# A change to a kernel

A Trainium2 kernel in raw Bass. Each change is traced through the code before it is run; then its result is given, and at the end why.

## The inputs

From the reference program:

~~~python
kernel_name = 'mk_gps_d2_gnn_r8_1a3e74'
~~~

The reference program's inputs, by name, type and shape:

~~~text
x: float32 [6250, 256]
src: int32 [200000]
dst: int32 [200000]
edge_weight: float32 [200000]
L0_gnn_Wq: float32 [256, 25]
L0_gnn_bq: float32 [25]
L0_gnn_Wk: float32 [256, 25]
L0_gnn_bk: float32 [25]
L0_mix_Wqkv: float32 [768, 256]
L0_mix_ln1_g: float32 [256]
L0_mix_ln1_b: float32 [256]
L0_mix_W1: float32 [256, 256]
L0_mix_b1: float32 [256]
L0_mix_W2: float32 [256, 256]
L0_mix_b2: float32 [256]
L0_mix_ln2_g: float32 [256]
L0_mix_ln2_b: float32 [256]
L0_ffn_attention_mask: float32 [8, 1, 1, 512]
L0_ffn_wr: float32 [256, 1]
L0_ffn_br: float32 [1]
L0_ffn_w1: float32 [256, 1024]
L0_ffn_b1: float32 [1024]
L0_ffn_w2: float32 [1024, 256]
L0_ffn_b2: float32 [256]
L1_gnn_W: float32 [256, 256]
L1_gnn_b: float32 [256]
L1_mix_Wq: float32 [256, 256]
L1_mix_Wk: float32 [256, 256]
L1_mix_Wv: float32 [256, 256]
L1_mix_Wm: float32 [256, 256]
L1_mix_W1: float32 [512, 512]
L1_mix_W2: float32 [512, 256]
L1_mix_g1: float32 [256]
L1_mix_b1: float32 [256]
L1_mix_g2: float32 [256]
L1_mix_b2: float32 [256]
L1_ffn_Wr: float32 [256, 8]
L1_ffn_br: float32 [8]
L1_ffn_W1: float32 [8, 256, 512]
L1_ffn_b1: float32 [8, 512]
L1_ffn_W2: float32 [8, 512, 256]
L1_ffn_b2: float32 [8, 256]
L1_ffn_gamma: float32 [256]
L1_ffn_beta: float32 [256]
~~~

## The kernel

This version passes the check below. Parts that the changes do not touch are left out, as marked.

~~~python
import concourse.bass as bass
from concourse import mybir
from contextlib import ExitStack
import numpy as np
F32 = mybir.dt.float32
I32 = mybir.dt.int32
BF16 = mybir.dt.bfloat16
U16 = mybir.dt.uint16
ALU = mybir.AluOpType
ACT = mybir.ActivationFunctionType
AX = mybir.AxisListType
P = 128
N, D, E = 6250, 256, 200000
KF = D // P
B = 125
# ... lines 16 to 19 left out
SUB = 4
G = P * SUB
NG = -(-E // G)
EP = NG * G
EC = EP // P
NS = NG + NB - 1
RING = 8
# ... lines 27 to 74 left out
def gps_kernel(nc, A, out):
# ... lines 76 to 93 left out
    def pb(c, name, shape=(P, 512), dt=F32):
        return c.enter_context(nc.psum_tensor(name, list(shape), dt))
# ... lines 96 to 104 left out
    with ctx:
# ... lines 106 to 121 left out
        X = sb(ctx, "X", [B, NB, D])
        room = sb(ctx, "room", [P, NB, D])
        U = room[0:B, :, :]
# ... lines 125 to 141 left out
        def own_room(p, n, after=False):
# ... lines 143 to 193 left out
        def sort_edges():
            names = ("dst", "src")
            with ExitStack() as c:
# ... lines 197 to 223 left out
                ps = [pb(c, f"head_ps_{n}") for n in names]
                ps2 = [pb(c, f"head_ps2_{n}") for n in names]
                ps3 = [pb(c, f"head_ps3_{n}") for n in names]
                psF = pb(c, "head_psF")
# ... lines 228 to 233 left out
                with nc.Block() as block:
# ... lines 235 to 282 left out
                    def _(dve):
# ... lines 284 to 316 left out
                        def bounds(which):
                            dve.wait_ge(cum_done[which], 1)
                            st(dve.tensor_scalar(bndi[:, :], ps2[which][0:NB, 0:1], 1.0 / G, 0.5 - 0.5 / G, ALU.mult, ALU.add))
# ... lines 320 to 505 left out
        def turn_rows(pe, psT, src, k):
            for f in range(KF):
                for b in range(CH):
                    at = (f * CH + b) * B
                    last = pe.transpose(psT[:, at:at + B], src(k, b)[:, f * P:(f + 1) * P], ident[0:B, 0:B])
# ... lines 511 to 515 left out
        def kv_sums(pe, psA, k_sb, v_sb, k):
            for f in range(KF):
                for b in range(CH):
                    last = pe.matmul(psA[:, f * (P + 1):(f + 1) * (P + 1)], k_sb[:, b, f * P:(f + 1) * P], v_sb[:, b * KF + f, :],
                                     start=(k == 0 and b == 0 and f == 0), stop=(k == NC - 1 and b == CH - 1 and f == KF - 1))
            return last
        def kv_blocks(dve, kvd, psA):
            for f in range(KF):
                for h in range(HH):
                    r, at = slice(h * HD, (h + 1) * HD), f * (P + 1)
                    dve.tensor_copy(kvd[r, f, h * HD:(h + 1) * HD], psA[r, at + h * HD:at + (h + 1) * HD])
                    last = dve.tensor_copy(kvd[r, f, P + h:P + h + 1], psA[r, at + P:at + P + 1])
# ... lines 528 to 554 left out
        def first_layer(edge, turns, batches):
            with ExitStack() as c:
# ... lines 557 to 575 left out
                bank = [pb(c, f"a_bank{i}") for i in range(8)]
                psT, psK, psV, psQ, psKT, psA = bank[0:6]
                psR, psM, psT2, psH, psY = bank[1], bank[2:4], bank[4], bank[6], [bank[7], bank[5]]
                psB = bank[6]
# ... lines 580 to 583 left out
                setup, turned, xT_done, k_mm, v_mm, qk_mm, a_mm, low_done, e_done, v_done, qk_done, k_done = (
                    sem("a_" + x) for x in ("setup", "turned", "xT", "k_mm", "v_mm", "qk_mm", "a_mm", "low", "e", "v", "qk", "k"))
# ... lines 586 to 591 left out
                with nc.Block() as block:
# ... lines 593 to 606 left out
                    def _(pe):
                        def turn(k):
                            pe.wait_ge(xT_done, k)
                            turn_rows(pe, psT, xn_rows, k).then_inc(turned, 1)
                        def sums(k):
                            pe.wait_ge(k_done, k + 1)
                            pe.wait_ge(v_done, k + 1)
                            kv_sums(pe, psA, k_sb[:, k % 2, :, :], v_sb[:, k % 2, :, :], k).then_inc(a_mm, 1)
                        pe.wait_ge(loaded, n_loads)
                        pe.wait_ge(setup, 3)
                        for j in range(KF):
                            for f in range(KF):
                                last = pe.matmul(psB[:, j:j + 1], w1[:, f, j * P:(j + 1) * P], o1[:, f:f + 1], start=(f == 0), stop=(f == KF - 1))
# ... lines 620 to 622 left out
                        for k in range(NC):
# ... lines 624 to 636 left out
                            pe.wait_ge(qk_done, 3 * k)
# ... lines 638 to 652 left out
                        turn_rows(pe, psT, xn_rows, 0).then_inc(turned, 1)
                        pe.wait_ge(rows_free, 1)
                        for t in range(NC + 1):
# ... lines 656 to 663 left out
                            if t + 1 < NC:
                                turn_rows(pe, psT, xn_rows, t + 1).then_inc(turned, 1)
# ... lines 666 to 699 left out
                    def _(act):
# ... lines 701 to 720 left out
                        act.wait_ge(turned, 1)
                        act.activation(xT[:, :, :].rearrange("p f t -> p (f t)"), psT[:, 0:KF * TOK], ACT.Copy).then_inc(xT_done, 1)
# ... lines 723 to 726 left out
                        for k in range(NC):
# ... lines 728 to 740 left out
                            if k + 1 < NC:
                                act.wait_ge(turned, k + 2)
                                act.activation(xT[:, :, :].rearrange("p f t -> p (f t)"), psT[:, 0:KF * TOK], ACT.Copy).then_inc(xT_done, 1)
                            q = psQ[0:B, 0:64 * CH].rearrange("p (b n) -> p b n", b=CH)
                            act.activation(q_all[:, k * CH:(k + 1) * CH, :], q[:, :, 0:SMALL], ACT.Tanh).then_inc(qk_done, 1)
                            act.activation(k_all[:, k * CH:(k + 1) * CH, :], q[:, :, SMALL:2 * SMALL], ACT.Copy).then_inc(qk_done, 1)
                            act.activation(edge["kT"][:, k * CH:(k + 1) * CH, :], psKT[:, 0:TOK].rearrange("p (b n) -> p b n", b=CH),
                                           ACT.Identity, bias=bk[:, 0:1]).then_inc(qk_done, 1)
                        act.wait_ge(qk_done, 3 * NC)
                        act.dma_start(rows(table0)[:, :, D:D + SMALL], q_all[:, :, :]).then_inc(stored, 16)
                        spill(len(batches) - 1)
                        act.wait_ge(turned, NC + 1)
                        act.wait_ge(qk_mm, NC)
                        act.activation(xT[:, :, :].rearrange("p f t -> p (f t)"), psT[:, 0:KF * TOK], ACT.Copy).then_inc(xT_done, 1)
                        act.wait_ge(rows_free, 1)
                        for t in range(NC + 1):
# ... lines 757 to 762 left out
                            if t + 1 < NC:
                                act.wait_ge(turned, NC + t + 2)
                                act.activation(xT[:, :, :].rearrange("p f t -> p (f t)"), psT[:, 0:KF * TOK], ACT.Copy).then_inc(xT_done, 1)
# ... lines 766 to 781 left out
                    def _(dve):
# ... lines 783 to 802 left out
                        st.mark(dve.tensor_tensor(b1[:, :], b1[:, :], psB[:, 0:KF], ALU.add))
# ... lines 804 to 823 left out
                        st(kv_blocks(dve, kvd, psA))
                        dve.wait_ge(qk_done, 3 * NC)
# ... lines 826 to 876 left out
        def second_layer(edge_l, turns, batches):
            BITS = 16
            with ExitStack() as c:
# ... lines 880 to 940 left out
                bank = [pb(c, f"b_bank{i}") for i in range(8)]
                psT = bank[0]
                psH, psY = bank[1:3], bank[3]
                ps = bank[4]
                psK, psV, psW, psA = bank[5], bank[6], bank[7], bank[4]
# ... lines 946 to 948 left out
                turned, xT_done, h_mm, h_done, y_mm, fin, norm_x, xn_done, pos_own, pos_done, stored = (
                    sem("b_" + x) for x in ("turned", "xT", "h_mm", "h", "y_mm", "fin", "norm_x", "xn", "pos_own", "positions", "stored"))
# ... lines 951 to 965 left out
                with nc.Block() as block:
# ... lines 967 to 981 left out
                    def _(pe):
# ... lines 983 to 990 left out
                        turn_rows(pe, psT, xn_rows, 0).then_inc(turned, 1)
# ... lines 992 to 999 left out
                        for k in range(NC):
# ... lines 1001 to 1007 left out
                            if k + 1 < NC:
                                turn_rows(pe, psT, xn_rows, k + 1).then_inc(turned, 1)
# ... lines 1010 to 1019 left out
                        def sums(k):
                            pe.wait_ge(k_done, k + 1)
                            pe.wait_ge(v_done, k + 1)
                            kv_sums(pe, psA, k_sb[:, k % 2, :, :], v_sb[:, k % 2, :, :], k).then_inc(a_mm, 1)
                        pe.wait_ge(xT_done, NC)
                        pe.wait_ge(xn_done, 1)
                        turn_rows(pe, psT, xn_rows, 0).then_inc(turned, 1)
                        for k in range(NC):
# ... lines 1028 to 1035 left out
                            if k + 1 < NC:
                                pe.wait_ge(xn_done, k + 2)
                                turn_rows(pe, psT, xn_rows, k + 1).then_inc(turned, 1)
# ... lines 1039 to 1043 left out
                        turn_rows(pe, psT, xn_rows, 0).then_inc(turned, 1)
                        for t in range(NC + 2):
# ... lines 1046 to 1053 left out
                            if t >= 2:
# ... lines 1055 to 1058 left out
                                turn_rows(pe, psT, lambda k, b: mrow[:, b, :], t).then_inc(turned3, 1)
                            if 1 <= t <= NC:
# ... lines 1061 to 1065 left out
                                turn_rows(pe, psT, lambda k, b: u[:, b, :], t).then_inc(turned2, 1)
# ... lines 1067 to 1086 left out
                            if t + 1 < NC:
                                if t:
                                    pe.wait_ge(uT_done, t)
                                turn_rows(pe, psT, xn_rows, t + 1).then_inc(turned, 1)
# ... lines 1091 to 1109 left out
                    def _(act):
# ... lines 1111 to 1129 left out
                        act.wait_ge(turned, 1)
                        act.wait_ge(sel_done, 1)
                        act.activation(flat(xT), psT[:, 0:KF * TOK], ACT.Copy).then_inc(xT_done, 1)
                        for k in range(NC):
# ... lines 1134 to 1138 left out
                            if k + 1 < NC:
                                act.wait_ge(turned, k + 2)
                                act.activation(flat(xT), psT[:, 0:KF * TOK], ACT.Copy).then_inc(xT_done, 1)
# ... lines 1142 to 1145 left out
                        act.wait_ge(turned, NC + 1)
                        act.wait_ge(h_mm, 8 * NC)
                        act.activation(flat(xT), psT[:, 0:KF * TOK], ACT.Copy).then_inc(xT_done, 1)
                        normed_rows(NC - 1)
                        for k in range(NC):
# ... lines 1151 to 1163 left out
                            if k + 1 < NC:
                                act.wait_ge(turned, NC + k + 2)
                                act.activation(flat(xT), psT[:, 0:KF * TOK], ACT.Copy).then_inc(xT_done, 1)
# ... lines 1167 to 1169 left out
                        act.wait_ge(turned, 2 * NC + 1)
                        act.activation(flat(xR[:, 0, :, :]), psT[:, 0:KF * TOK], ACT.Copy).then_inc(xT_done, 1)
                        for t in range(NC + 2):
# ... lines 1173 to 1185 left out
                            if t >= 2:
                                act.wait_ge(turned3, t - 1)
                                act.wait_ge(r_mm, 2 * (t - 2))
                                act.activation(flat(mT), psT[:, 0:KF * TOK], ACT.Copy).then_inc(mT_done, 1)
                            if 1 <= t <= NC:
                                act.wait_ge(turned2, t)
                                act.wait_ge(g_mm, t - 1)
                                act.activation(flat(uT), psT[:, 0:KF * TOK], ACT.Copy).then_inc(uT_done, 1)
# ... lines 1194 to 1204 left out
                            if t + 1 < NC:
                                act.wait_ge(turned, 2 * NC + t + 2)
                                if t >= 3:
                                    act.wait_ge(r_mm, 2 * (t - 2))
                                act.activation(flat(xR[:, (t + 1) % 4, :, :]), psT[:, 0:KF * TOK], ACT.Copy).then_inc(xT_done, 1)
# ... lines 1210 to 1212 left out
                    def _(dve):
# ... lines 1214 to 1336 left out
                        st(kv_blocks(dve, kvd, psA))
# ... lines 1338 to 1410 left out
        def transposed(c, name, srcs):
# ... lines 1412 to 1414 left out
            psT = [pb(c, f"{name}_psT{i}") for i in range(n_src)]
            staged, turned, xT_done = (sem(name + x) for x in ("_staged", "_turned", "_xT"))
            def stage_rows(act, k):
                for i, src in enumerate(srcs):
                    act.wait_ge(turned, k)
                    act.activation(stage[:, i, :, :], src[0:B, bass.ds(k * CH, CH), :], ACT.Copy).then_inc(staged, 1)
            def turn(pe, k):
                pe.wait_ge(staged, k * n_src + n_src)
                for i in range(n_src):
                    for f in range(KF):
                        for b in range(CH):
                            at = (f * CH + b) * B
                            last = pe.transpose(psT[i][:, at:at + B], stage[:, i, b, f * P:(f + 1) * P], ident[0:B, 0:B])
                last.then_inc(turned, 1)
# ... lines 1429 to 1439 left out
            def act_chunks(act, rest):
                def chunk(k, end):
                    act.wait_ge(turned, k + 1)
                    for i in range(n_src):
                        act.activation(xT[:, i * KF:(i + 1) * KF, :].rearrange("p f t -> p (f t)"),
                                       psT[i][:, 0:KF * TOK], ACT.Copy).then_inc(xT_done, 1)
# ... lines 1446 to 1453 left out
        def mlp(name, srcs, experts, width, func, per, final, setup, extra, store):
            nk, nf = KF * len(srcs), width // P
            with ExitStack() as c:
# ... lines 1457 to 1463 left out
                psH = [pb(c, f"{name}_psH{i}") for i in range(2)]
                psY = [pb(c, f"{name}_psY{e}") for e in range(len(experts))]
# ... lines 1466 to 1531 left out
        def edge_walk(name, which, table, width, rec_t, rec_free):
# ... lines 1533 to 1538 left out
            group_ready = [sem(f"{name}_group{s}") for s in range(RING)]
            rec_ready = [sem(f"{name}_rec{s}") for s in range(RING)]
            got = [pool_dma_sem(f"{name}_got{s}") for s in range(RING)]
            arrived, used, settled = (sem(f"{name}_{x}") for x in ("arrived", "used", "settled"))
            def each_group(eng, body):
                for s in range(RING):
                    body(0, s)
                with loop(eng, T - 1) as u:
                    for s in range(RING):
                        body(u + 1, s)
                for s in range(NG - T * RING):
                    body(T, s)
            def load_records(eng, g, dst, ready):
                eng.dma_start(dst.rearrange("p s w -> p (s w)"),
                              rec_v[bass.ds(g, 1), :, :].rearrange("g p w -> (g p) w")).then_inc(ready, 16)
            def sp_part(sp):
                def arrive(t, s):
                    sp.wait_ge(got[s], t * (16 * SUB) + 16 * SUB)
                    sp.sem_inc(arrived, 1)
                def body(t, s):
                    load_records(sp, t * RING + s, rec_g[:, s, :, :], group_ready[s])
                    if near(t, s, -LAG):
                        arrive(*near(t, s, -LAG))
                each_group(sp, body)
                for g in range(NG - LAG, NG):
                    arrive(g // RING, g % RING)
            def pool_part(pool):
                def body(t, s):
                    pool.wait_ge(group_ready[s], t * 16 + 16)
                    if not (isinstance(t, int) and t == 0):
                        n = pool.value_load(first_step[which][0:1, bass.ds((t - 1) * RING + s + 1, 1)], min_val=1, max_val=NS)
                        pool.wait_ge(used, n)
                    settle(pool, cell[0:1, 0:1], settled, t * RING + s)
                    for j in range(SUB):
                        pool.indirect_dma_start(out=rows_t[:, s, j, :], out_offset=None, in_=table,
                                                in_offset=bass.IndirectOffsetOnAxis(ap=rec_g[:, s, j, 1:2].bitcast(I32), axis=0)).then_inc(got[s], 16)
                each_group(pool, body)
            def group_of(eng, x):
                return eng.value_load(step_grp[which][0:1, bass.ds(x, 1)], min_val=0, max_val=NG - 1)
            def step_records(act, t, s):
                g = group_of(act, step(t, s))
                act.wait_ge(rec_free[s], t)
                load_records(act, g, rec_t[:, s, :, :], rec_ready[s])
            def slot_of(g):
                return bass.ds(g % RING, 1)
            return rows_t, rec_ready, arrived, used, sp_part, pool_part, group_of, step_records, slot_of
        def each_step(eng, steps, per, body):
            T = NS // RING
            for s in range(RING):
                body(0, s)
            with loop(eng, T - 2, steps, per) as u:
                for s in range(RING):
                    body(u + 1, s)
            for s in range(RING):
                body(T - 1, s)
        def step(t, s):
            return t * RING + s
        def near(t, s, n):
            if isinstance(t, int) and not 0 <= t * RING + s + n < NS:
                return None
            return t + (s + n) // RING, (s + n) % RING
        def begins(t, s, n=1):
            return isinstance(t, int) and t * RING + s < n
        def edge_softmax(edge):
            name, W = "gat", D + SMALL
            kT, m, l = edge["kT"], edge["m"], edge["l"]
            SC = 1.0 / float(np.sqrt(SMALL))
            with ExitStack() as c:
                rec_t = sb(c, name + "_rec", [P, RING, SUB, RW])
                lf = sb(c, name + "_lf", [P, RING, SUB])
                lk = sb(c, name + "_lk", [P, RING, SUB], BF16)
                kTs = sb(c, name + "_kTs", [P, 2, B])
                free = RING * SUB * W
                def room_for(p, n):
                    nonlocal free
                    free += 2 * n
                    return XN[0:p, :, :].rearrange("p b d -> p (b d)")[:, free - 2 * n:free].rearrange("p (a n) -> p a n", a=2)
                qT, S, pT = room_for(P, P), room_for(B, G), room_for(B, G)
                q_rows = room_for(P, SUB * PAD)
                pE = sb(c, name + "_pE", [P, 2, SUB * B])
# ... lines 1619 to 1627 stand in the diff
                added = [sem(f"{name}_added{i}") for i in range(2)]
                near_done = [sem(f"{name}_near{s}") for s in range(RING)]
                turned = [sem(f"{name}_turned{s}") for s in range(RING)]
                rows_t, rec_ready, arrived, used, sp_part, pool_part, group_of, step_records, slot_of = edge_walk(
                    name, 0, table0, W, rec_t, near_done)
                with nc.Block() as block:
                    @block.sync
                    def _(sp):
                        sp_part(sp)
                    @block.gpsimd
                    def _(pool):
                        pool_part(pool)
                    @block.tensor
                    def _(pe):
                        def turn(t, s):
                            x = step(t, s)
                            pe.wait_ge(q_ready, x + 1)
                            pe.wait_ge(near_done[s], t + 1)
                            if not begins(t, s):
                                pe.wait_ge(qk_done, x)
                                pe.wait_ge(pen_done, x)
                            pe.transpose(psA[:, 0:P], q_rows[:, s % 2, :], ident[:, :])
                            for j in range(SUB):
                                last = pe.transpose(psB[0:B, j * P:(j + 1) * P],
                                                    lk[:, s, j:j + 1].broadcast_to([P, B]), ident16[:, :])
                            last.then_inc(turned[s], 1)
                        def scores(t, s):
                            x, d = step(t, s), s % 2
                            pe.wait_ge(qk_done, x + 1)
                            if not begins(t, s):
                                pe.wait_ge(s_done, x)
                            for j in range(SUB):
                                r = slice(j * PAD, (j + 1) * PAD)
                                last = pe.matmul(psS[0:B, j, :], kTs[r, d, :], qT[r, d, :], start=True, stop=True)
                            last.then_inc(s_mm, 1)
                        def weights(t, s):
                            x, d = step(t, s), s % 2
                            pe.wait_ge(e_done, x + 1)
                            pe.wait_ge(p_done, x)
                            for j in range(SUB):
                                last = pe.transpose(psP[:, j * B:(j + 1) * B], pT[:, d, j * P:(j + 1) * P], ident[0:B, 0:B])
                            last.then_inc(p_turned, 1)
# ... lines 1670 to 1679 stand in the diff
                        def body(t, s):
                            if near(t, s, 1):
                                scores(*near(t, s, 1))
                            if near(t, s, 2):
                                turn(*near(t, s, 2))
                            if near(t, s, -1):
                                sums(*near(t, s, -1))
                            weights(t, s)
                        pe.wait_ge(pads, 1)
                        turn(0, 0)
                        turn(0, 1)
                        scores(0, 0)
                        each_step(pe, None, 0, body)
                        sums(NS // RING - 1, RING - 1)
                    @block.scalar
                    def _(act):
                        def qk(t, s):
                            d = s % 2
                            b = act.value_load(step_blk[0][0:1, bass.ds(step(t, s), 1)], min_val=0, max_val=NB - 1)
                            act.wait_ge(turned[s], t + 1)
                            if not begins(t, s, 2):
                                act.wait_ge(s_mm, step(t, s) - 1)
                            act.activation(kTs[:, d, :], one(kT[:, bass.ds(b, 1), :]), ACT.Copy)
                            act.activation(qT[:, d, :], psA[:, 0:P], ACT.Copy).then_inc(qk_done, 1)
                        def take_q(t, s):
                            g = group_of(act, step(t, s))
                            act.wait_ge(arrived, g + 1)
                            if not begins(t, s, 2):
                                u, v = near(t, s, -2)
                                act.wait_ge(turned[v], u + 1)
                            act.activation(q_rows[:, s % 2, :].rearrange("p (s n) -> p s n", s=SUB)[:, :, 0:SMALL],
                                           rows_t[:, slot_of(g), :, D:W].rearrange("p a s w -> p (a s) w"), ACT.Copy).then_inc(q_ready, 1)
                        def body(t, s):
                            d, x = s % 2, step(t, s)
                            if near(t, s, AHEAD):
                                step_records(act, *near(t, s, AHEAD))
                            if near(t, s, 3):
                                take_q(*near(t, s, 3))
                            act.wait_ge(s_done, x + 1)
                            act.activation(pT[:, d, :], S[:, d, :], ACT.Exp, bias=nm[:, d:d + 1], scale=SC, accum_out=rs[:, d:d + 1])
                            act.activation(sc[:, d:d + 1], df[:, d:d + 1], ACT.Exp).then_inc(e_done, 1)
                            if near(t, s, 2):
                                qk(*near(t, s, 2))
                            act.wait_ge(p_turned, x + 1)
                            act.activation(pE[:, d, :], psP[:, 0:SUB * B], ACT.Copy).then_inc(p_done, 1)
                        for i in range(AHEAD):
                            step_records(act, 0, i)
                        act.wait_ge(pads, 1)
                        for i in range(2):
                            take_q(0, i)
                        qk(0, 0)
                        take_q(0, 2)
                        qk(0, 1)
                        each_step(act, None, 0, body)
                    @block.vector
                    def _(dve):
                        st = Steps(dve, own)
                        def targets(t, s):
                            x = step(t, s)
                            dve.wait_ge(rec_ready[s], t * 16 + 16)
                            st(dve.tensor_scalar(lf[:, s, :], rec_t[:, s, :, 0], step_node[0][:, bass.ds(x, 1)], -1.0, ALU.subtract, ALU.max))
                            dve.tensor_scalar(lk[:, s, :], lf[:, s, :], float(B), None, ALU.min).then_inc(near_done[s], 1)
                        def masks(t, s):
                            d = s % 2
                            dve.wait_ge(turned[s], t + 1)
                            dve.tensor_scalar(pen[:, d, :], psB[0:B, :], iota_p[0:B, 0:1], -BIG, ALU.not_equal, ALU.mult).then_inc(pen_done, 1)
                        def maxima(t, s):
                            x, d = step(t, s), s % 2
                            b = dve.value_load(step_blk[0][0:1, bass.ds(x, 1)], min_val=0, max_val=NB - 1)
                            mb = m[:, bass.ds(b, 1)]
                            dve.wait_ge(pen_done, x + 1)
                            dve.wait_ge(s_mm, x + 1)
                            if not begins(t, s, 2):
                                dve.wait_ge(e_done, x - 1)
                            st.all()
                            st.mark(dve.tensor_copy(mo[:, d:d + 1], mb))
                            st(dve.tensor_tensor_reduce(out=S[:, d, :].rearrange("p (j n) -> p j n", j=SUB), in0=psS[0:B, :, :],
                                                        in1=pen[:, d, :].rearrange("p (j n) -> p j n", j=SUB), scale=1.0, scalar=-BIG,
                                                        op0=ALU.add, op1=ALU.max, accum_out=mx[:, d:d + 1]))
                            st(dve.tensor_tensor(mn[:, d:d + 1], mo[:, d:d + 1], mx[:, d:d + 1], ALU.max))
                            st(dve.tensor_scalar(nm[:, d:d + 1], mn[:, d:d + 1], -SC, None, ALU.mult))
                            dve.scalar_tensor_tensor(df[:, d:d + 1], mo[:, d:d + 1], SC, nm[:, d:d + 1], ALU.mult, ALU.add).then_inc(s_done, 1)
                            st.mark(dve.tensor_copy(mb, mn[:, d:d + 1]))
                        def add(t, s):
                            d = s % 2
                            b = dve.value_load(step_blk[0][0:1, bass.ds(step(t, s), 1)], min_val=0, max_val=NB - 1)
                            lb, ub = l[:, bass.ds(b, 1)], one(U[:, bass.ds(b, 1), :])
                            dve.wait_ge(used, step(t, s) + 1)
# ... lines 1768 to 1774 stand in the diff
                            st.mark(dve.tensor_copy(scl[:, d:d + 1], sc[:, d:d + 1]))
                            st.mark(dve.tensor_copy(rsl[:, d:d + 1], rs[:, d:d + 1]))
                        def body(t, s):
                            if near(t, s, 1):
                                maxima(*near(t, s, 1))
                            if near(t, s, 3):
                                targets(*near(t, s, 3))
                            if near(t, s, 2):
                                masks(*near(t, s, 2))
                            if near(t, s, -1):
                                add(*near(t, s, -1))
                            keep(t, s)
                        dve.memset(q_rows[:, :, :], 0.0).then_inc(pads, 1)
                        for i in range(3):
                            targets(0, i)
                        masks(0, 0)
                        masks(0, 1)
                        maxima(0, 0)
                        each_step(dve, st, RING * 9, body)
                        add(NS // RING - 1, RING - 1)
        def edge_sums():
            name = "gcn"
            with ExitStack() as c:
                rec_t = sb(c, name + "_rec", [P, RING, SUB, RW])
                lk = sb(c, name + "_lk", [P, 2, SUB])
                pE = sb(c, name + "_pE", [P, 2, SUB, B])
                psE = [pb(c, f"{name}_psE{i}") for i in range(2)]
                rec_free = [sem(f"{name}_rec_free{s}") for s in range(RING)]
                rows_t, rec_ready, arrived, used, sp_part, pool_part, group_of, step_records, slot_of = edge_walk(
                    name, 1, table1, D, rec_t, rec_free)
                own = sem(name + "_own")
                added = [sem(f"{name}_added{i}") for i in range(2)]
                with nc.Block() as block:
                    @block.sync
                    def _(sp):
                        sp_part(sp)
                    @block.gpsimd
                    def _(pool):
                        pool_part(pool)
                    @block.scalar
                    def _(act):
                        with loop(act, NS // RING) as t:
                            for s in range(RING):
                                step_records(act, t, s)
                    @block.tensor
                    def _(pe):
                        with loop(pe, NS // RING) as t:
                            for s in range(RING):
                                d = s % 2
                                g = group_of(pe, t * RING + s)
                                pe.wait_ge(arrived, g + 1)
                                pe.wait_ge(rec_free[s], t + 1)
                                pe.wait_ge(added[d], t * (RING // 2) + s // 2)
                                for j in range(SUB):
                                    last = pe.matmul(psE[d][0:B, 0:D], pE[:, d, j, :],
                                                     rows_t[:, slot_of(g), j, :].rearrange("p a w -> p (a w)"),
                                                     start=(j == 0), stop=(j == SUB - 1))
                                last.then_inc(used, 1)
                    @block.vector
                    def _(dve):
                        st = Steps(dve, own)
                        def weights(t, s):
                            x, d = t * RING + s, s % 2
                            dve.wait_ge(rec_ready[s], t * 16 + 16)
                            if near(t, s, -2):
                                dve.wait_ge(used, x - 1)
                            st(dve.tensor_scalar(lk[:, d, :], rec_t[:, s, :, 0], step_node[1][:, bass.ds(x, 1)], None, ALU.subtract))
                            for j in range(SUB):
                                last = dve.tensor_scalar(pE[:, d, j, :], iota_n[:, :], lk[:, d, j:j + 1], rec_t[:, s, j, 2:3],
                                                         ALU.is_equal, ALU.mult)
                            last.then_inc(rec_free[s], 1)
                        def body(t, s):
                            d = s % 2
                            if near(t, s, 1):
                                weights(*near(t, s, 1))
                            b = dve.value_load(step_blk[1][0:1, bass.ds(t * RING + s, 1)], min_val=0, max_val=NB - 1)
                            ub = one(X[:, bass.ds(b, 1), :])
                            dve.wait_ge(used, t * RING + s + 1)
                            dve.wait_ge(added[1 - d], t * (RING // 2) + (s + 1) // 2)
                            dve.tensor_tensor(ub, ub, psE[d][0:B, 0:D], ALU.add).then_inc(added[d], 1)
                        weights(0, 0)
                        each_step(dve, st, RING, body)
        def norm_and_route(topi, topw):
# ... lines 1858 to 1860 left out
            with ExitStack() as c:
# ... lines 1862 to 1870 left out
                psC, ps, ps2, ps3 = pb(c, name + "_psC"), pb(c, name + "_ps"), pb(c, name + "_ps2"), pb(c, name + "_ps3")
# ... lines 1872 to 2066 left out
~~~

## The check

Each version is built for the chip and then run in the instruction-level simulator with its race detector on. The run must end, and the outputs must be finite and agree with the reference within bounds. A version can fail by a data race, a semaphore race, a deadlock, NaN or inf, wrong values, a read of memory that it has not written, or a refusal by the build. The simulator fills memory that was never written with NaN and refuses most reads of bytes that still belong to an earlier tile.

## Change 1, to the kernel above

~~~diff
--- before.py
+++ after.py
@@ -1619,9 +1619,10 @@
                 pen = sb(c, name + "_pen", [B, 2, G])
                 mx, mo, mn, nm, df, sc, rs, scl, rsl = (
                     sb(c, f"{name}_{x}", [B, 2]) for x in ("mx", "mo", "mn", "nm", "df", "sc", "rs", "scl", "rsl"))
-                psA, psB, psP = pb(c, name + "_psA"), pb(c, name + "_psB", dt=BF16), pb(c, name + "_psP")
+                psT, psP = pb(c, name + "_psT"), pb(c, name + "_psP")
+                psA, psB = psT[:, 0:P], psT[:, P:P + G // 2].bitcast(BF16)
                 psS = pb(c, name + "_psS", (P, SUB * 512)).rearrange("p (j n) -> p j n", j=SUB)[:, :, 0:P]
-                psE = pb(c, name + "_psE")
+                psE = [pb(c, f"{name}_psE{i}") for i in range(2)]
                 q_ready, pads = sem(name + "_q_rows"), sem(name + "_pads")
                 qk_done, pen_done, s_mm, s_done, e_done, p_turned, p_done, own, ready = (
                     sem(f"{name}_{x}") for x in ("qk", "pen", "s_mm", "s", "e", "p_turned", "p", "own", "ready"))
@@ -1670,10 +1671,10 @@
                         def sums(t, s):
                             x, d = step(t, s), s % 2
                             pe.wait_ge(p_done, x + 1)
-                            pe.wait_ge(added[1 - d], t * (RING // 2) + (s + 1) // 2)
+                            pe.wait_ge(added[d], t * (RING // 2) + s // 2)
                             g = group_of(pe, x)
                             for j in range(SUB):
-                                last = pe.matmul(psE[0:B, 0:D], pE[:, d, j * B:(j + 1) * B],
+                                last = pe.matmul(psE[d][0:B, 0:D], pE[:, d, j * B:(j + 1) * B],
                                                  rows_t[:, slot_of(g), j, 0:D].rearrange("p a w -> p (a w)"),
                                                  start=(j == 0), stop=(j == SUB - 1))
                             last.then_inc(used, 1)
@@ -1768,7 +1769,7 @@
                             st.all()
                             st.mark(dve.scalar_tensor_tensor(lb, lb, scl[:, d:d + 1], rsl[:, d:d + 1], ALU.mult, ALU.add))
                             dve.wait_ge(added[1 - d], t * (RING // 2) + (s + 1) // 2)
-                            dve.scalar_tensor_tensor(ub, ub, scl[:, d:d + 1], psE[0:B, 0:D], ALU.mult, ALU.add).then_inc(added[d], 1)
+                            dve.scalar_tensor_tensor(ub, ub, scl[:, d:d + 1], psE[d][0:B, 0:D], ALU.mult, ALU.add).then_inc(added[d], 1)
                         def keep(t, s):
                             d = s % 2
                             dve.wait_ge(e_done, step(t, s) + 1)
~~~

### Trace

1. The hunks in order.
 - Allocation: `psA` and `psB` lose their own tensors and become columns 0:128 and 128:384 (fp32) of one bank `psT`, the second viewed as 512 BF16. `psE` becomes a list of two banks.
 - `sums`: the wait moves from `added[1 - d]` with `(s + 1) // 2` to `added[d]` with `s // 2`, and the matmul writes `psE[d]`.
 - `add`: reads `psE[d]`; its wait and increment stay.

2. Does PSUM still fit? Before: psA, psB, psP, four banks of psS, and psE, eight in all. After: psT, psP, four of psS, two of psE, again eight. In psT the used bytes end at 384*4 = 1536, below 2048. The names `gat_psT`, `gat_psE0` and `gat_psE1` do not clash in the printed scope.

3. Are the views legal? `psT[:, P:P + G // 2]` with G = 512 is 256 fp32 columns, so BF16 gives 512. Slice j covers 128 BF16, or 256 bytes, from byte 512 + 256j. Each transpose writes an even, contiguous run starting on a 4-byte boundary, so the paired 2-byte writes land at their own addresses. `lk` and `ident16` are BF16, as the output is. Nothing accumulates in psT, so cleared written-bits do no harm there, and the data of psA survives the later transposes.

4. Does `sums` wait for the right read of `psE[d]`?
 - x=0: `added[0] >= 0`; x=1: `added[1] >= 0`, both banks fresh.
 - x=2: `added[0] >= 1`, the add of step 0.
 - x=9 (t=1, s=1): `added[1] >= 4`, the adds of 1, 3, 5, 7.
 - Last, s=7 in the last t: `added[1] >= 4t + 3`, the add of two steps before.
 Each count names the previous reader of that very bank. `start=(j == 0)` on one parity clears only its own bank. DVE reads after `used >= x + 1`, whose increment sits on the last matmul.

5. Did the dropped `added[1 - d]` wait protect anything else? pE[d] is rewritten by ACT after `p_turned >= x + 1`. PE issues sums(x-1) before weights(x), and matmuls complete in program order, so the read by sums(x-2) is over. Row slots depend on `used`, still attached to the matmuls. U is ordered by DVE's own `added[1 - d]` wait: add of x=8 (t=1, s=0) needs `added[1] >= 4`, the add of 7. `added` still has one incrementing engine and monotone counts. These paths are sound.

6. Can PE overwrite psT while it is being read? `turn` for x >= 1 has `pe.wait_ge(qk_done, x)` and `pe.wait_ge(pen_done, x)` ahead of both sets of transposes. For x=1 both must be 1; for x=9 both must be 9. All earlier ACT and DVE reads are therefore over. `turned[s]` is on the last transpose, so neither reader starts while PE writes. PE against either reader closes.

7. What orders the two readers against each other? ACT in `qk` waits `turned[s] >= t + 1`, then runs `act.activation(qT[:, d, :], psA[:, 0:P], ACT.Copy)`, partitions 0 to 127. DVE in `masks` waits the same `turned[s] >= t + 1`, then reads `psB[0:B, :]`, partitions 0 to 124. Both are now in bank psT and in all four quadrants.
 At x=0, ACT has only `s_mm` as another wait, skipped by `begins(t, s, 2)`; DVE has none. At x=9, ACT adds `s_mm >= 8`, which concerns scores of step 7, while DVE's masks(9) follows body(7)'s maxima(8). Neither ACT's `qk_done` increment for x nor DVE's `pen_done` increment for x is awaited by the other before its read of x. maxima waits for `pen_done` and `s_mm`, and the latter implies qk_done, but only after masks of that step has been issued. The pair is unordered on every trip.

8. Does a pair of reads matter when the columns are disjoint? The Trainium skill's PSUM page counts two engines on one bank and quadrant at once as a collision, ScalarE read with VectorE read included, at disjoint columns too, and says the hardware does not arbitrate. Before the change the two reads lay in separate banks. ACT runs the kTs copy first, but DVE's 512-column mask instruction can still overlap the psA copy.

9. Weighing: the double-buffered accumulator, the bank budget and the PE overwrite all close. The ACT and DVE reads of psT after the same `turned[s]` do not, and they are met first at step 0. The remaining doubt is whether the detector treats two reads in one bank as a conflict; the bytes are disjoint and the values would otherwise be right. The forecast is a PSUM bank conflict, with a pass as the main alternative.

Verdict before the run: it fails with a data race (chance of passing: 42 in 100).

### Result

The version failed with a data race.

~~~text
PsumBankConflict: PSUM bank conflict (core 0): Activation READ(gat_psT) and the earlier DVE READ(gat_psT) both use PSUM bank 0, partitions 0-31, and nothing orders them: the earlier instruction is DVE instruction #2111 and engine Activation is only synchronized with DVE instructions through #2106.
Prior Instruction I-11726 : DVE TensorScalarPtr wait:S[gat_turned0]>=1 out=[dt.float32@gat_pen_set:[[1024, 125], [1, 512]]] in=[dt.bfloat16@gat_psT_set+256:[[1024, 125], [1, 512]], dt.float32@iota_p_set:[[1, 125], [1, 1]], -1000000000000000000000000000000] op0=AluOpType.not_equal reverse0=False op1=AluOpType.mult reverse1=False apply_transpose=False is_tensor_scalar_addr=False is_scalar_tensor_tensor=False is_tensor_tensor_scan=False negate_second_output=False  update:S[gat_pen]++1
Current Instruction I-10248 : ACT Activation out=[dt.float32@XN_set+8992:[[12800, 128], [1, 128]]] in=[dt.float32@gat_psT_set:[[512, 128], [1, 128]], 0, 1, 0] func=ActivationFunctionType.Copy  update:S[gat_qk]++1
~~~

## Trying a fix

Step 7 found it. `Activation READ(gat_psT)`, I-10248, is the `psA` copy in `qk`; the earlier DVE read, I-11726, is #2111, the `psB` read in `masks`, behind `gat_turned0` >= 1. ACT knows DVE only through #2106. `masks` must first await that step's `qk_done`.

~~~diff
--- before.py
+++ after.py
@@ -1744,4 +1744,5 @@
                             d = s % 2
                             dve.wait_ge(turned[s], t + 1)
+                            dve.wait_ge(qk_done, step(t, s) + 1)
                             dve.tensor_scalar(pen[:, d, :], psB[0:B, :], iota_p[0:B, 0:1], -BIG, ALU.not_equal, ALU.mult).then_inc(pen_done, 1)
                         def maxima(t, s):
~~~

The copy of `psA` for step x now precedes the mask read, and `turn(x + 1)` waits for `pen_done` before the next copy can start. The new risk is deadlock: `masks(x + 2)` needs `qk(x + 2)`, whose chain needs only `maxima(x)` and `masks(x + 1)` from DVE, both issued earlier; the opening order also closes. Only ACT increments `qk_done`. A fault hidden in the banks of `psE` or the shared view remains possible, but a pass is likely. Chance of passing: 90 in 100.

The patched version passed the check.

The run confirms that the pair is ordered and that nothing deadlocks; the patched version was not run on a chip. The patch cures the fault and gives up the overlap of the mask with ACT's copies. The forecast's "needs only `maxima(x)` and `masks(x + 1)`" is false: `pe.wait_ge(near_done[s], t + 1)` also needs `targets(x + 2)`, and the earlier `sums(x - 2)` needs `add(x - 4)`. DVE issues both before `masks(x + 2)`. ACT's `step_records` waits for an earlier `targets` too, at a distance set by `AHEAD`, whose value is among the left-out lines; for that link only the run speaks. The fix's "`masks` must first await" is too strict: a wait for the step's `pen_done` before the `psA` copy in `qk` would order the pair as well, though that version was not run.

## Why change 1 failed

The rule goes by bank and quadrant, not by bytes: two engines may not use one PSUM bank and quadrant at the same time, two reads of disjoint columns included. It stands in the checker's message and in the Trainium skill's PSUM page. Before the change, separate `psA` and `psB` tensors kept these reads in different banks.

A run on a chip would be harmed whenever the reads overlap: that page reports error 1004 and mostly wrong read data. This kernel was not run on one.

The trace in hindsight. Steps 7 and 8 decided it, and step 9 expected the pair at step 0. The recount agrees: eight banks before and after; psT ends at byte 1536; `added[1] >= 4` at step 9 covers the adds of 1, 3, 5 and 7; `s_mm >= 8` covers scores of step 7. Step 9's doubt whether the detector objects to two reads is settled: it does. The patched version keeps the two `psE` banks and the `added[d]` wait, which agrees with steps 4 and 5. Step 3 states the dtype of `ident16`, whose definition is among the left-out lines; the deciding steps 7 and 8 rest on printed lines.

To carry over. When two PSUM tensors are merged into one bank, list every engine that touches either part, reads included, and find the wait that orders each pair of engines whose accesses share a quadrant of it; a shared wait on the producer does not order its two readers.
